# PSUM bank assignment for the modulated-linear prologue of a fused modulated-linear plus GRU kernel

A Trainium2 kernel in raw Bass, reviewed for correctness before it was run.

## The reference

~~~python
import numpy as np
import jax
import jax.numpy as jnp
def _softmax(x, axis=-1):
    return jax.nn.softmax(x, axis=axis)
def _gelu(x):
    return jax.nn.gelu(x, approximate=True)
def _silu(x):
    return jax.nn.silu(x)
def _sigmoid(x):
    return jax.nn.sigmoid(x)
def _layernorm(x, axis=-1, eps=1e-05):
    m = jnp.mean(x, axis=axis, keepdims=True)
    v = jnp.var(x, axis=axis, keepdims=True)
    return (x - m) / jnp.sqrt(v + eps)
def _scatter_add(tgt, idx, src, axis=0):
    return tgt.at[idx].add(src)
def _segment_sum(src, seg, n):
    return jax.ops.segment_sum(src, seg, n)
kernel_name = 'mk_cond_resid_d2_seqx_r4_0b37c4'
def setup_inputs(seed: int=0):
    np.random.seed(seed)
    _w = jnp.asarray
    def _rec_inputs():
        import jax
        import jax.numpy as jnp
        _rk = jax.random.key(seed)
        x = -0.000125 + 0.9999 * jax.random.normal(jax.random.fold_in(_rk, 1), (8, 256, 256), jnp.float32)
        _lenS = 256 - jax.random.randint(jax.random.fold_in(_rk, 7), (8,), 0, max(1, 256 // 4) + 1, jnp.int32)
        _lenS2 = 256 - jax.random.randint(jax.random.fold_in(_rk, 8), (8,), 0, max(1, 256 // 4) + 1, jnp.int32)
        cond_1024 = 0.00513981 + 1.0024 * jax.random.normal(jax.random.fold_in(_rk, 11), (8, 256), jnp.float32)
        return (x, cond_1024)
    x, cond_1024 = _rec_inputs()
    def _L0_cond_setup():
        import jax, jax.numpy as jnp
        import numpy as np
        IN_FEATURES = 256
        OUT_FEATURES = 256
        BATCH = 32
        SEQ = 256
        EPS = 1e-08
        key = jax.random.key(seed)
        k1, k2, k3 = jax.random.split(key, 3)
        Efou = jax.random.normal(k1, (BATCH, SEQ, IN_FEATURES), dtype=jnp.float32)
        y = jax.random.normal(k2, (BATCH, IN_FEATURES), dtype=jnp.float32)
        weight = jax.random.normal(k3, (IN_FEATURES, OUT_FEATURES), dtype=jnp.float32)
        return {'Efou': Efou, 'y': y, 'weight': weight}
    _L0_cond_all = _L0_cond_setup()
    _L0_cond_in = {k: v for k, v in _L0_cond_all.items() if k in ('weight',)}
    del _L0_cond_all
    def _L1_cond_setup():
        import jax, jax.numpy as jnp
        import numpy as np
        B, T, C = (64, 128, 256)
        key = jax.random.key(seed)
        ks = jax.random.split(key, 17)
        s_in = 1.0 / np.sqrt(C)
        def lin(kw, kb, fan_in):
            s = 1.0 / np.sqrt(fan_in)
            W = jax.random.uniform(kw, (C, fan_in), jnp.float32, -s, s)
            b = jax.random.uniform(kb, (C,), jnp.float32, -s, s)
            return (W, b)
        Wxz, bxz = lin(ks[0], ks[1], C)
        Whz, bhz = lin(ks[2], ks[3], C)
        Wxr, bxr = lin(ks[4], ks[5], C)
        Whr, bhr = lin(ks[6], ks[7], C)
        Wxh, bxh = lin(ks[8], ks[9], C)
        Whh, bhh = lin(ks[10], ks[11], C)
        Whq, bhq = lin(ks[12], ks[13], C)
        X = jax.random.normal(ks[14], (B, T, C), jnp.float32)
        h0 = jax.random.normal(ks[15], (B, C), jnp.float32)
        return {'X': X, 'h0': h0, 'Wxz': Wxz, 'bxz': bxz, 'Whz': Whz, 'bhz': bhz, 'Wxr': Wxr, 'bxr': bxr, 'Whr': Whr, 'bhr': bhr, 'Wxh': Wxh, 'bxh': bxh, 'Whh': Whh, 'bhh': bhh, 'Whq': Whq, 'bhq': bhq}
    _L1_cond_all = _L1_cond_setup()
    _L1_cond_in = {k: v for k, v in _L1_cond_all.items() if k in ('Wxz', 'bxz', 'Whz', 'bhz', 'Wxr', 'bxr', 'Whr', 'bhr', 'Wxh', 'bxh', 'Whh', 'bhh', 'Whq', 'bhq')}
    del _L1_cond_all
    return {'x': x, 'cond_1024': cond_1024, 'L0_cond_weight': _L0_cond_in['weight'], 'L1_cond_Wxz': _L1_cond_in['Wxz'], 'L1_cond_bxz': _L1_cond_in['bxz'], 'L1_cond_Whz': _L1_cond_in['Whz'], 'L1_cond_bhz': _L1_cond_in['bhz'], 'L1_cond_Wxr': _L1_cond_in['Wxr'], 'L1_cond_bxr': _L1_cond_in['bxr'], 'L1_cond_Whr': _L1_cond_in['Whr'], 'L1_cond_bhr': _L1_cond_in['bhr'], 'L1_cond_Wxh': _L1_cond_in['Wxh'], 'L1_cond_bxh': _L1_cond_in['bxh'], 'L1_cond_Whh': _L1_cond_in['Whh'], 'L1_cond_bhh': _L1_cond_in['bhh'], 'L1_cond_Whq': _L1_cond_in['Whq'], 'L1_cond_bhq': _L1_cond_in['bhq']}
def reference(x, cond_1024, L0_cond_weight, L1_cond_Wxz, L1_cond_bxz, L1_cond_Whz, L1_cond_bhz, L1_cond_Wxr, L1_cond_bxr, L1_cond_Whr, L1_cond_bhr, L1_cond_Wxh, L1_cond_bxh, L1_cond_Whh, L1_cond_bhh, L1_cond_Whq, L1_cond_bhq):
    import jax
    import jax.numpy as jnp
    def _L0_cond_ref(Efou, y, weight):
        import jax, jax.numpy as jnp
        import numpy as np
        IN_FEATURES = 256
        OUT_FEATURES = 256
        BATCH = 32
        SEQ = 256
        EPS = 1e-08
        scale = 1.0 / np.sqrt(np.float32(weight.shape[0]))
        ys = y * scale
        d = jax.lax.rsqrt(jnp.einsum('bi,io->bo', ys * ys, weight * weight) + EPS)
        out = jnp.einsum('bsi,io->bso', Efou * ys[:, None, :], weight) * d[:, None, :]
        return out
    def _L1_cond_ref(X, h0, Wxz, bxz, Whz, bhz, Wxr, bxr, Whr, bhr, Wxh, bxh, Whh, bhh, Whq, bhq):
        import jax, jax.numpy as jnp
        import numpy as np
        B, T, C = (64, 128, 256)
        Xz = jnp.einsum('btc,hc->tbh', X, Wxz) + bxz
        Xr = jnp.einsum('btc,hc->tbh', X, Wxr) + bxr
        Xh = jnp.einsum('btc,hc->tbh', X, Wxh) + bxh
        def step(H, xs):
            xz, xr, xh = xs
            Z = jax.nn.sigmoid(xz + H @ Whz.T + bhz)
            R = jax.nn.sigmoid(xr + H @ Whr.T + bhr)
            H_tilda = jnp.tanh(xh + R * H @ Whh.T + bhh)
            H_new = Z * H + (1.0 - Z) * H_tilda
            Y = H_new @ Whq.T + bhq
            return (H_new, Y)
        _, Ys = jax.lax.scan(step, h0, (Xz, Xr, Xh))
        return jnp.transpose(Ys, (1, 0, 2))
    x = x + _L0_cond_ref(x, cond_1024, L0_cond_weight)
    x = x + _L1_cond_ref(x, cond_1024, L1_cond_Wxz, L1_cond_bxz, L1_cond_Whz, L1_cond_bhz, L1_cond_Wxr, L1_cond_bxr, L1_cond_Whr, L1_cond_bhr, L1_cond_Wxh, L1_cond_bxh, L1_cond_Whh, L1_cond_bhh, L1_cond_Whq, L1_cond_bhq)
    return x
_drawn_inputs = setup_inputs
def setup_inputs(seed=0):
    import zlib
    import numpy as np
    out = dict(_drawn_inputs(seed))
    spreads = {}
    factors = {'L1_cond_bxz': 25.497,
     'L1_cond_Whz': 3.857,
     'L1_cond_bhz': 27.414,
     'L1_cond_Wxr': 21.502,
     'L1_cond_bxr': 64.0,
     'L1_cond_Whr': 50.116,
     'L1_cond_bhr': 64.0,
     'L1_cond_bxh': 5.111,
     'L1_cond_bhh': 5.653}
    for name, (base, spread) in spreads.items():
        noise = np.random.default_rng([zlib.crc32(name.encode()), seed]).standard_normal(out[name].shape)
        drawn = base * np.exp(spread * noise) if base else spread * noise
        out[name] = jnp.asarray(drawn.astype(out[name].dtype))
    for name, factor in factors.items():
        out[name] = (out[name] * factor).astype(out[name].dtype)
    return out
~~~

## The kernel before

This version failed with a data race:

~~~text
PsumBankConflict: PSUM bank conflict (core 0): PE WRITE(z_bank) and the earlier DVE READ(z_bank) both use PSUM bank 4, partitions 0-31, and nothing orders them: the earlier instruction is DVE instruction #22 and engine PE is only synchronized with DVE instructions through #19. Two engines may not access one 2048-byte PSUM bank within the same 32-partition quadrant at the same time, reads included and whether or not their bytes overlap (here partitions 0-127 on DVE and 0-127 on PE): the bank is one single-ported RAM per partition and the hardware does not arbitrate. On trn2 the NEFF runs to completion and NRT reports TRAINIUM_NC_ERROR_TYPE_PSUM_COLLISION (NRT_EXEC_COMPLETED_WITH_ERR, code 1004), a colliding read can return corrupted data and a colliding Activation or DVE write is mostly dropped; measured for every pairing of a PE write, an Activation read or write and a DVE read or write in one block, clean across quadrants and across banks. Order the two with a semaphore wait, or put them on different banks. (neuron-cc's scheduler fences such pairs, in a pass concourse does not run; Tile serializes the accesses to each PSUM bank.)
Prior Instruction I-602 : DVE TensorTensor wait:S[linp_ready]>=2 out=[dt.float32@lin_set+512:[[4096, 128], [1, 512]]] in=[dt.float32@z_bank_set:[[512, 128], [1, 512]], dt.float32@d_set:[[16, 128], [0, 64], [1, 8]]] op=AluOpType.mult 
[cut]
~~~

~~~python
import concourse.bass as bass
from concourse import mybir
from contextlib import ExitStack
def modulated_linear_then_gru(
    nc: bass.Bass,
    x_cm: bass.AP,
    cond_cm: bass.AP,
    w_mod_cm: bass.AP,
    w_in_cm: bass.AP,
    w_rec_cm: bass.AP,
    w_out_cm: bass.AP,
    gate_bias: bass.AP,
    out_bias: bass.AP,
    out: bass.AP,
):
    fp32 = mybir.dt.float32
    bf16 = mybir.dt.bfloat16
    ALU = mybir.AluOpType
    ACT = mybir.ActivationFunctionType
    P = 128
    KC = x_cm.shape[1]
    C = P * KC
    B = cond_cm.shape[2]
    T = x_cm.shape[2] // B
    BLOCK = 16
    BC = BLOCK * B
    BODY = 2 * BLOCK
    ITERS = T // BODY
    NB = T // BLOCK
    GROUPS = 4
    GC = T * B // GROUPS
    PARTS = 3
    R, Z, G = 0, 1, 2
    EPS = 1e-8
    SCALE = float(C) ** -0.5
    ctx = ExitStack()
    with ctx:
        def sb(name, shape, dt=fp32):
            return ctx.enter_context(nc.sbuf_tensor(name, shape, dt))
        def pb(name):
            return ctx.enter_context(nc.psum_tensor(name, [P, 512], fp32))
        def sem(name):
            return ctx.enter_context(nc.semaphore(name))
        x = sb("x", [P, KC, T * B])
        x1 = sb("x1", [P, KC, (1 + NB + 1) * BC])
        cond = sb("cond", [P, KC, B])
        w_mod = sb("w_mod", [P, KC, C])
        w_in = sb("w_in", [P, 3, KC, C])
        w_rec = sb("w_rec", [P, 3, KC, C])
        w_rec_rest = sb("w_rec_rest", [P, 3, KC, C])
        w_rec_rest2 = sb("w_rec_rest2", [P, 3, KC, C])
        w_in_rest = sb("w_in_rest", [P, 3, KC, C])
        w_in_rest2 = sb("w_in_rest2", [P, 3, KC, C])
        w_out_rest = sb("w_out_rest", [P, KC, C])
        w_out_rest2 = sb("w_out_rest2", [P, KC, C])
        x1_rest = sb("x1_rest", [P, KC, (1 + NB + 1) * BC])
        x1_rest2 = sb("x1_rest2", [P, KC, (1 + NB + 1) * BC])
        w_part = [sb(f"w_part{i}", [P, 3, KC, C], bf16) for i in range(PARTS)]
        w_out = sb("w_out", [P, KC, C])
        bq = sb("bq", [P, KC])
        gate_bx_bh = sb("gate_bx_bh", [P, 2, 3, KC])
        bias = sb("bias", [P, 3, KC])
        z_in = sb("z_in", [P, 2, KC, BLOCK, B])
        ys = sb("ys", [P, KC, B])
        ys_sq = sb("ys_sq", [P, KC, B])
        w_mod_sq = sb("w_mod_sq", [P, KC, C])
        d_sq = sb("d_sq", [P, KC, B])
        minus_half = sb("minus_half", [P, KC, B])
        d = sb("d", [P, KC, B])
        xs = sb("xs", [P, KC, T, B])
        lin = sb("lin", [P, KC, T, B])
        PART = 3 * B
        hidden = sb("hidden", [P, KC, BODY, PARTS * PART])
        r_hidden = sb("r_hidden", [P, KC, PARTS, B])
        r_gate = sb("r_gate", [P, KC, B])
        z_sum = sb("z_sum", [P, KC, B])
        z_pre = sb("z_pre", [P, KC, B])
        scan_mul = sb("scan_mul", [P, KC, PART])
        result = sb("result", [P, 2, KC, BC])
        def high(words):
            return words.bitcast(bf16).rearrange(
                {2: "p (c two) -> p c two", 3: "p k (c two) -> p k c two",
                 4: "p g k (c two) -> p g k c two"}[len(words.shape)], two=2)[..., 1]
        hidden_bf = hidden[:, :, :, :].bitcast(bf16)
        r_hidden_bf = r_hidden[:, :, :, :].rearrange("p k g b -> p k (g b)").bitcast(bf16)
        every_chunk = slice(0, KC)
        def h_word(k, slot, part=0):
            return hidden[:, k, slot, PART * part + 2:PART * (part + 1):3]
        def h_parts(k, slot, lo, hi):
            return hidden_bf[:, k, slot, 2 * PART * lo + 5:2 * PART * hi:6]
        def rh_parts(k, lo, hi):
            return r_hidden_bf[:, k, 2 * B * lo + 1:2 * B * hi:2]
        chunk_bank = [[pb(f"chunk_bank{p}{k}") for k in range(KC)] for p in range(2)]
        z_bank = pb("z_bank")
        z_rec_bank = pb("z_rec_bank")
        y_bank = pb("y_bank")
        lin_bank = [chunk_bank[1], [z_bank, y_bank]]
        def pre(parity, gate, m, lo, hi):
            if gate == Z:
                return z_bank[:, m * BC + lo * B:m * BC + hi * B]
            at = 0 if gate == R else BC
            return chunk_bank[parity][m][:, at + lo * B:at + hi * B]
        ld_cond, ld_wmod, ld_bias, ld_bq = sem("ld_cond"), sem("ld_wmod"), sem("ld_bias"), sem("ld_bq")
        ld_x = [sem(f"ld_x{i}") for i in range(GROUPS)]
        ld_win, ld_wrec, ld_wout = sem("ld_win"), sem("ld_wrec"), sem("ld_wout")
        dve_step = sem("dve_step")
        ys_ready = sem("ys_ready")
        wsq_ready = sem("wsq_ready")
        dsq_ready = sem("dsq_ready")
        d_sq_ready = sem("d_sq_ready")
        exponent_ready = sem("exponent_ready")
        d_ready = sem("d_ready")
        bias_ready = sem("bias_ready")
        in0_ready = sem("in0_ready")
        hidden_clear = sem("hidden_clear")
        part_ready = sem("part_ready")
        rest_ready = sem("rest_ready")
        bulk_rest = sem("bulk_rest")
        bulk_parts = sem("bulk_parts")
        x1_own = sem("x1_own")
        x1_parts = sem("x1_parts")
        z_ready = sem("z_ready")
        xs_ready = sem("xs_ready")
        linp_ready = sem("linp_ready")
        lin_ready = sem("lin_ready")
        x1_ready = sem("x1_ready")
        y_ready = sem("y_ready")
        res_ready = sem("res_ready")
        stored = [sem(f"stored{q}") for q in range(2)]
        pre_r = [sem(f"pre_r{k}") for k in range(KC)]
        rec_z = sem("rec_z")
        pre_g = [sem(f"pre_g{k}") for k in range(KC)]
        r_ready = [sem(f"r_ready{k}") for k in range(KC)]
        g_ready = [sem(f"g_ready{k}") for k in range(KC)]
        rh_ready = [sem(f"rh_ready{k}") for k in range(KC)]
        rh_rest = sem("rh_rest")
        rh_rest2 = sem("rh_rest2")
        z_summed = sem("z_summed")
        pre_z = sem("pre_z")
        h_ready = [sem(f"h_ready{k}") for k in range(KC)]
        h_rest = [sem(f"h_rest{k}") for k in range(KC)]
        h_rest2 = sem("h_rest2")
        block = ctx.enter_context(nc.Block())
        @block.sync
        def _(sp):
            sp.dma_start(cond[:, :, :], cond_cm).then_inc(ld_cond, 16)
            for q in range(2):
                sp.sem_inc(stored[q], 16)
            for k in range(KC):
                sp.sem_inc(g_ready[k], 1)
            sp.dma_start(x[:, :, 0:GC], x_cm[:, :, 0:GC]).then_inc(ld_x[0], 16)
            sp.dma_start(w_rec[:, :, :, :], w_rec_cm).then_inc(ld_wrec, 16)
            for i in range(1, GROUPS):
                at = slice(i * GC, (i + 1) * GC)
                sp.dma_start(x[:, :, at], x_cm[:, :, at]).then_inc(ld_x[i], 16)
            sp.dma_start(w_out[:, :, :], w_out_cm).then_inc(ld_wout, 16)
            def store(n, parity):
                sp.wait_ge(res_ready, (n + 1) * KC)
                sp.dma_start(out[:, :, bass.ds(n * BC, BC)], result[:, 1 - parity, :, :]
                             ).then_inc(stored[1 - parity], 16)
            with sp.Fori(0, ITERS) as it:
                for p in range(2):
                    store(it * 2 + p, p)
            store(NB, 0)
            sp.wait_ge(stored[0], 16 + 16 * ITERS)
            sp.wait_ge(stored[1], 16 + 16 * (ITERS + 1))
        @block.gpsimd
        def _(pool):
            nc.gpsimd.memset(minus_half[:, :, :], -0.5).then_inc(exponent_ready, 1)
            nc.gpsimd.memset(x1[:, :, 0:BC], 0.0)
            nc.gpsimd.memset(hidden[:, :, BLOCK:BODY - 1, 2::3], 0.0).then_inc(hidden_clear, 1)
            nc.gpsimd.memset(x1[:, :, (1 + NB) * BC:], 0.0).then_inc(x1_ready, 1)
            pool.wait_ge(exponent_ready, 1)
            pool.wait_ge(d_sq_ready, 1)
            nc.gpsimd.tensor_tensor(d[:, :, :], d_sq[:, :, :], minus_half[:, :, :], ALU.pow).then_inc(d_ready, 1)
            def split_weight(w, rest, rest2, nth):
                nc.gpsimd.tensor_tensor(rest[...], w[...], high(w[...]), ALU.subtract).then_inc(bulk_rest, 1)
                pool.wait_ge(bulk_rest, nth)
                nc.gpsimd.tensor_tensor(rest2[...], rest[...], high(rest[...]), ALU.subtract).then_inc(bulk_parts, 1)
            for i in range(GROUPS):
                pool.wait_ge(lin_ready, i + 1)
                for k in range(KC):
                    add = nc.gpsimd.tensor_tensor(
                        x1[:, k, BC + i * GC:BC + (i + 1) * GC],
                        lin[:, k, :, :].rearrange("p t b -> p (t b)")[:, i * GC:(i + 1) * GC],
                        x[:, k, i * GC:(i + 1) * GC], ALU.add)
                add.then_inc(x1_ready, 1)
                if i == 0:
                    pool.wait_ge(ld_wout, 16)
                    split_weight(w_out, w_out_rest, w_out_rest2, 1)
                if i == 1:
                    pool.wait_ge(ld_win, 16)
                    split_weight(w_in, w_in_rest, w_in_rest2, 2)
            pool.wait_ge(x1_ready, 1 + GROUPS)
            with pool.Fori(0, NB) as n:
                cols = bass.ds((n + 1) * BC, BC)
                nc.gpsimd.tensor_tensor(x1_rest[:, :, cols], x1[:, :, cols], high(x1[:, :, :])[:, :, cols],
                                        ALU.subtract).then_inc(x1_own, 1)
                pool.wait_ge(x1_own, n + 1)
                nc.gpsimd.tensor_tensor(x1_rest2[:, :, cols], x1_rest[:, :, cols], high(x1_rest[:, :, :])[:, :, cols],
                                        ALU.subtract).then_inc(x1_parts, 1)
        @block.scalar
        def _(act):
            act.dma_start(w_mod[:, :, :], w_mod_cm).then_inc(ld_wmod, 16)
            act.dma_start(gate_bx_bh[:, :, :, :], gate_bias).then_inc(ld_bias, 16)
            act.dma_start(w_in[:, :, :, :], w_in_cm).then_inc(ld_win, 16)
            act.dma_start(bq[:, :], out_bias).then_inc(ld_bq, 16)
            act.wait_ge(ld_wrec, 16)
            nc.scalar.activation(w_part[0][:, :, :, :], high(w_rec[:, :, :, :]), ACT.Copy)
            act.wait_ge(rest_ready, 1)
            nc.scalar.activation(w_part[1][:, :, :, :], high(w_rec_rest[:, :, :, :]), ACT.Copy)
            act.wait_ge(rest_ready, 2)
            nc.scalar.activation(w_part[2][:, :, :, :], high(w_rec_rest2[:, :, :, :]), ACT.Copy
                                 ).then_inc(part_ready, 1)
            act.wait_ge(bias_ready, 1)
            with act.Fori(0, ITERS) as it:
                for s in range(BODY):
                    t = it * BODY + s
                    p, j = s // BLOCK, s % BLOCK
                    for k in range(KC):
                        act.wait_ge(pre_r[k], t + 1)
                        nc.scalar.activation(r_gate[:, k, :], pre(p, R, k, j, j + 1),
                                             ACT.Sigmoid, bias=bias[:, R, k:k + 1]).then_inc(r_ready[k], 1)
                    act.wait_ge(pre_z, t + 1)
                    nc.scalar.activation(scan_mul[:, :, 2::3], z_pre[:, :, :], ACT.Sigmoid, scale=-1.0)
                    for k in range(KC):
                        act.wait_ge(pre_g[k], t + 1)
                        nc.scalar.activation(hidden[:, k, (s - 1) % BODY, 3:3 + PART:3], pre(p, G, k, j, j + 1),
                                             ACT.Tanh, bias=bias[:, G, k:k + 1]).then_inc(g_ready[k], 1)
        @block.vector
        def _(dve):
            done = [0]
            def own(ins):
                done[0] += 1
                ins.then_inc(dve_step, 1)
                dve.wait_ge(dve_step, done[0])
            def split_h(slot, t1):
                for k in range(KC):
                    dve.wait_ge(h_ready[k], t1)
                    nc.vector.tensor_tensor(h_word(k, slot, 1), h_word(k, slot), h_parts(k, slot, 0, 1), ALU.subtract
                                            ).then_inc(h_rest[k], 1)
                dve.wait_ge(h_rest[1], t1)
                nc.vector.tensor_tensor(h_word(every_chunk, slot, 2), h_word(every_chunk, slot, 1),
                                        h_parts(every_chunk, slot, 1, 2), ALU.subtract).then_inc(h_rest2, 1)
                nc.vector.tensor_copy(hidden[:, :, slot, 4:4 + PART:3], h_word(every_chunk, slot))
            dve.wait_ge(ld_cond, 16)
            own(nc.vector.tensor_scalar(ys[:, :, :], cond[:, :, :], SCALE, None, ALU.mult))
            nc.vector.tensor_tensor(ys_sq[:, :, :], ys[:, :, :], ys[:, :, :], ALU.mult).then_inc(ys_ready, 1)
            dve.wait_ge(ld_wmod, 16)
            nc.vector.tensor_tensor(w_mod_sq[:, :, :], w_mod[:, :, :], w_mod[:, :, :], ALU.mult).then_inc(wsq_ready, 1)
            def scale_x(i):
                dve.wait_ge(ld_x[i], 16)
                steps = slice(i * T // GROUPS, (i + 1) * T // GROUPS)
                for k in range(KC):
                    mul = nc.vector.tensor_tensor(
                        xs[:, k, steps, :], x[:, k, i * GC:(i + 1) * GC].rearrange("p (t b) -> p t b", b=B),
                        ys[:, k, :].unsqueeze(1).to_broadcast([P, T // GROUPS, B]), ALU.mult)
                mul.then_inc(xs_ready, 1)
            def modulate(i):
                dve.wait_ge(linp_ready, i + 1)
                steps = slice(i * T // GROUPS, (i + 1) * T // GROUPS)
                for k in range(KC):
                    mul = nc.vector.tensor_tensor(
                        lin[:, k, steps, :], lin_bank[i % 2][k][:, :].rearrange("p (t b) -> p t b", b=B),
                        d[:, k, :].unsqueeze(1).to_broadcast([P, T // GROUPS, B]), ALU.mult)
                mul.then_inc(lin_ready, 1)
            scale_x(0)
            dve.wait_ge(ld_bias, 16)
            own(nc.vector.tensor_tensor(bias[:, :, :], gate_bx_bh[:, 0, :, :], gate_bx_bh[:, 1, :, :], ALU.add))
            nc.vector.memset(scan_mul[:, :, 0::3], 0.0)
            nc.vector.memset(scan_mul[:, :, 1::3], -1.0).then_inc(bias_ready, 1)
            for k in range(KC):
                nc.vector.tensor_copy(h_word(k, BODY - 1), cond[:, k, :]).then_inc(h_ready[k], 1)
            dve.wait_ge(dsq_ready, 1)
            nc.vector.tensor_scalar(d_sq[:, :, :], z_rec_bank[:, 0:KC * B].rearrange("p (k b) -> p k b", k=KC),
                                    EPS, None, ALU.add).then_inc(d_sq_ready, 1)
            split_h(BODY - 1, 1)
            for i in range(1, GROUPS):
                scale_x(i)
                if i == 1:
                    dve.wait_ge(d_ready, 1)
                modulate(i - 1)
                if i == 2:
                    dve.wait_ge(ld_wrec, 16)
                    nc.vector.tensor_tensor(w_rec_rest[:, :, :, :], w_rec[:, :, :, :], high(w_rec[:, :, :, :]),
                                            ALU.subtract).then_inc(rest_ready, 1)
            modulate(GROUPS - 1)
            dve.wait_ge(rest_ready, 1)
            nc.vector.tensor_tensor(w_rec_rest2[:, :, :, :], w_rec_rest[:, :, :, :], high(w_rec_rest[:, :, :, :]),
                                    ALU.subtract).then_inc(rest_ready, 1)
            def take_z(parity, m):
                nc.vector.tensor_scalar(z_in[:, parity, m, :, :].rearrange("p s b -> p (s b)"), z_bank[:, m * BC:(m + 1) * BC],
                                        bias[:, Z, m:m + 1], None, ALU.add)
            dve.wait_ge(in0_ready, 1)
            for m in range(KC):
                take_z(0, m)
            dve.wait_ge(ld_bq, 16)
            def finish(it, n, parity, k):
                if k == 0:
                    dve.wait_ge(stored[1 - parity], it * 16 + 16)
                nc.vector.scalar_tensor_tensor(
                    out=result[:, 1 - parity, k, :], in0=y_bank[:, k * BC:(k + 1) * BC], scalar=bq[:, k:k + 1],
                    in1=x1[:, k, bass.ds(n * BC, BC)], op0=ALU.add, op1=ALU.add).then_inc(res_ready, 1)
            with dve.Fori(0, ITERS) as it:
                for s in range(BODY):
                    t = it * BODY + s
                    p, j = s // BLOCK, s % BLOCK
                    n = it * 2 + p
                    before = (s - 1) % BODY
                    for k in range(KC):
                        dve.wait_ge(r_ready[k], t + 1)
                        nc.vector.tensor_tensor(r_hidden[:, k, 0, :], r_gate[:, k, :], h_word(k, before),
                                                ALU.mult).then_inc(rh_ready[k], 1)
                    dve.wait_ge(rh_ready[1], t + 1)
                    nc.vector.tensor_tensor(r_hidden[:, :, 1, :], r_hidden[:, :, 0, :],
                                            r_hidden_bf[:, :, 1:2 * B:2], ALU.subtract).then_inc(rh_rest, 1)
                    dve.wait_ge(rec_z, t + 1)
                    nc.vector.tensor_reduce(
                        z_sum[:, :, :],
                        z_rec_bank[:, 0:KC * PARTS * B].rearrange("p (m g b) -> p m b g", m=KC, g=PARTS),
                        axis=mybir.AxisListType.X, op=ALU.add).then_inc(z_summed, 1)
                    dve.wait_ge(rh_rest, t + 1)
                    nc.vector.tensor_tensor(r_hidden[:, :, 2, :], r_hidden[:, :, 1, :],
                                            r_hidden_bf[:, :, 2 * B + 1:4 * B:2], ALU.subtract).then_inc(rh_rest2, 1)
                    dve.wait_ge(z_summed, t + 1)
                    nc.vector.tensor_tensor(
                        z_pre[:, :, :], z_sum[:, :, :],
                        z_in[:, p, :, j, :],
                        ALU.add).then_inc(pre_z, 1)
                    if j in (5, 6):
                        if j == 5:
                            dve.wait_ge(y_ready, n + 1)
                        finish(it, n, p, j - 5)
                    if j in (9, 10):
                        if j == 9:
                            dve.wait_ge(z_ready, n + 1)
                        take_z(1 - p, j - 9)
                    for k in range(KC):
                        dve.wait_ge(g_ready[k], t + 2)
                        nc.vector.tensor_tensor_scan(hidden[:, k, s, 0:PART], scan_mul[:, k, :],
                                                     hidden[:, k, before, 2:2 + PART], 0.0, ALU.mult, ALU.add
                                                     ).then_inc(h_ready[k], 1)
                    split_h(s, t + 2)
            dve.wait_ge(y_ready, NB + 1)
            for k in range(KC):
                finish(ITERS, NB, 0, k)
        @block.tensor
        def _(pe):
            def product(cols, w, m, moving, first):
                for k in range(KC):
                    mm = nc.tensor.matmul(cols, w[:, k, m * P:(m + 1) * P], moving(k),
                                          start=(first and k == 0), stop=True, skip_group_check=True)
                return mm
            def in_tile(n, parity, gate, m, k):
                first = k == 0 and (gate == R or (gate == Z and m == 0))
                return nc.tensor.matmul(pre(parity, gate, m, 0, BLOCK), w_in[:, gate, k, m * P:(m + 1) * P],
                                        x1[:, k, bass.ds((n + 1) * BC, BC)],
                                        start=first, stop=True, skip_group_check=True)
            def out_tile(parity, m, k):
                return nc.tensor.matmul(y_bank[:, m * BC:(m + 1) * BC], w_out[:, k, m * P:(m + 1) * P],
                                        h_word(k, slice(parity * BLOCK, (parity + 1) * BLOCK)),
                                        start=(m == 0 and k == 0), stop=True, skip_group_check=True)
            PRODUCTS = ((0, 0), (1, 0), (2, 0), (0, 1), (1, 1), (0, 2))
            W_IN = [high(w[:, :, :, :]) for w in (w_in, w_in_rest, w_in_rest2)]
            X1 = [high(x[:, :, :]) for x in (x1, x1_rest, x1_rest2)]
            W_OUT = [high(w[:, :, :]) for w in (w_out, w_out_rest, w_out_rest2)]
            BULK = [("out", None, m, k, i) for m in range(KC) for k in range(KC) for i in range(6)] + \
                [("in", gate, m, k, i) for gate in (Z, R, G) for m in range(KC) for k in range(KC) for i in range(6)]
            def bulk(at, n, p):
                what, gate, m, k, i = BULK[at]
                wp, part = PRODUCTS[i]
                cols = slice(m * P, (m + 1) * P)
                first = k == 0 and i == 0
                last = k == KC - 1 and m == KC - 1 and i == 5
                if what == "out":
                    mm = nc.tensor.matmul(y_bank[:, m * BC:(m + 1) * BC], W_OUT[wp][:, k, cols],
                                          h_parts(k, slice((1 - p) * BLOCK, (2 - p) * BLOCK), part, part + 1),
                                          start=(first and m == 0), stop=True, skip_group_check=True)
                    if last:
                        mm.then_inc(y_ready, 1)
                else:
                    if gate == Z and first and m == 0:
                        pe.wait_ge(x1_parts, n + 1)
                    mm = nc.tensor.matmul(pre(1 - p, gate, m, 0, BLOCK), W_IN[wp][:, gate, k, cols],
                                          X1[part][:, k, bass.ds((n + 1 + 1) * BC, BC)],
                                          start=first and (gate == R or (gate == Z and m == 0)),
                                          stop=True, skip_group_check=True)
                    if gate == Z and last:
                        mm.then_inc(z_ready, 1)
            def rec(cols, gate, m, k, wp, moving, first=False):
                return nc.tensor.matmul(cols, w_part[wp][:, gate, k, m * P:(m + 1) * P], moving,
                                        start=first, stop=True, skip_group_check=True)
            pe.wait_ge(ys_ready, 1)
            pe.wait_ge(wsq_ready, 1)
            for m in range(KC):
                mm = product(z_rec_bank[:, m * B:(m + 1) * B], w_mod_sq, m, lambda k: ys_sq[:, k, :], m == 0)
            mm.then_inc(dsq_ready, 1)
            pe.wait_ge(ld_wmod, 16)
            for i in range(GROUPS):
                pe.wait_ge(xs_ready, i + 1)
                if i >= 2:
                    pe.wait_ge(lin_ready, i - 1)
                for m in range(KC):
                    mm = product(lin_bank[i % 2][m][:, :], w_mod, m,
                                 lambda k: xs[:, k, i * T // GROUPS:(i + 1) * T // GROUPS, :]
                                 .rearrange("p t b -> p (t b)"), True)
                mm.then_inc(linp_ready, 1)
                if i == 1:
                    pe.wait_ge(ld_win, 16)
                    pe.wait_ge(x1_ready, 2)
                    for gate in (R, Z, G):
                        for m in range(KC):
                            for k in range(KC):
                                mm = in_tile(0, 0, gate, m, k)
                    mm.then_inc(in0_ready, 1)
            pe.wait_ge(lin_ready, GROUPS)
            pe.wait_ge(part_ready, 1)
            pe.wait_ge(bulk_parts, 2)
            pe.wait_ge(hidden_clear, 1)
            FIRST_PART = ((0, 0), (0, 1), (1, 0), (1, 1))
            with pe.Fori(0, ITERS) as it:
                for s in range(BODY):
                    t = it * BODY + s
                    p, j = s // BLOCK, s % BLOCK
                    n = it * 2 + p
                    before = (s - 1) % BODY
                    def gate_products(gate, parts, done, ready, bank1_read, rest, rest2):
                        for k, m in FIRST_PART:
                            if m == 0:
                                pe.wait_ge(ready[k], t + 1)
                            elif k == 0:
                                pe.wait_ge(bank1_read, t + 1)
                            for wp in range(PARTS):
                                rec(pre(p, gate, m, j, j + 1), gate, m, k, wp, parts(k, 0, 1))
                        def second(m, k):
                            for wp in range(2):
                                rec(pre(p, gate, m, j, j + 1), gate, m, k, wp, parts(k, 1, 2))
                        def third(m):
                            for k in range(KC):
                                mm = rec(pre(p, gate, m, j, j + 1), gate, m, k, 0, parts(k, 2, 3))
                            mm.then_inc(done[m], 1)
                        for k in range(KC):
                            if k < len(rest):
                                pe.wait_ge(rest[k], t + 1)
                            second(0, k)
                        second(1, 0)
                        pe.wait_ge(rest2, t + 1)
                        third(0)
                        second(1, 1)
                        third(1)
                    gate_products(R, lambda k, lo, hi: h_parts(k, before, lo, hi), pre_r, h_ready, g_ready[1],
                                  h_rest, h_rest2)
                    for m in range(KC):
                        for k in range(KC):
                            for wp in range(3):
                                mm = rec(z_rec_bank[:, m * PARTS * B:(m + 1) * PARTS * B], Z, m, k, wp,
                                         h_parts(k, before, 0, PARTS), m == 0 and k == 0 and wp == 0)
                    mm.then_inc(rec_z, 1)
                    bulk(6 * j, n, p)
                    gate_products(G, rh_parts, pre_g, rh_ready, r_ready[1], [rh_rest], rh_rest2)
                    for i in range(1, 6):
                        bulk(6 * j + i, n, p)
            for k in range(KC):
                pe.wait_ge(h_ready[k], T + 1)
            pe.wait_ge(res_ready, KC * NB)
            for m in range(KC):
                for k in range(KC):
                    mm = out_tile(1, m, k)
            mm.then_inc(y_ready, 1)
def kernel(**inputs):
    import numpy as np
    import concourse.bacc as bacc
    from concourse.bass_utils import run_bass_kernel_spmd
    def channel_major(a):
        return np.ascontiguousarray(np.asarray(a).T.reshape(-1, 128, a.shape[0]).transpose(1, 0, 2))
    x = np.asarray(inputs["x"])
    nb, nt, nch = x.shape
    w = {g: (inputs[f"L1_cond_Wx{g}"], inputs[f"L1_cond_Wh{g}"]) for g in "rzh"}
    arrays = {
        "x_cm": channel_major(x.transpose(1, 0, 2).reshape(nt * nb, nch)),
        "cond_cm": channel_major(inputs["cond_1024"]),
        "w_mod_cm": channel_major(np.asarray(inputs["L0_cond_weight"]).T),
        "w_in_cm": np.ascontiguousarray(np.stack([channel_major(w[g][0]) for g in "rzh"], 1)),
        "w_rec_cm": np.ascontiguousarray(np.stack([channel_major(w[g][1]) for g in "rzh"], 1)),
        "w_out_cm": channel_major(inputs["L1_cond_Whq"]),
        "gate_bias": np.ascontiguousarray(np.stack(
            [[inputs[f"L1_cond_b{a}{g}"].reshape(-1, 128) for g in "rzh"] for a in "xh"]).transpose(3, 0, 1, 2)),
        "out_bias": np.ascontiguousarray(np.asarray(inputs["L1_cond_bhq"]).reshape(-1, 128).T),
    }
    nc = bacc.Bacc("TRN2", target_bir_lowering=False, num_devices=1)
    args = [nc.dram_tensor(k, a.shape, mybir.dt.from_np(a.dtype), kind="ExternalInput").ap() for k, a in arrays.items()]
    out = nc.dram_tensor("out_cm", (128, nch // 128, (nt + 16) * nb), mybir.dt.from_np(x.dtype), kind="ExternalOutput").ap()
    modulated_linear_then_gru(nc, *args, out)
    got = run_bass_kernel_spmd(nc, [arrays], core_ids=[0]).results[0]["out_cm"]
    return np.ascontiguousarray(got[:, :, 16 * nb:].reshape(128, nch // 128, nt, nb).transpose(3, 2, 1, 0).reshape(nb, nt, nch))
~~~

## The change

The kernel computes a style-modulated linear layer with a residual. It then runs a 256-step GRU over the result, using three-way bf16 splits of weights, state and inputs to keep fp32 accuracy on the tensor engine. The change moves one of the four prologue scratch banks from `z_bank` to `z_rec_bank`. The block-0 input projections for the update gate can then be written to `z_bank` while the vector engine still evacuates the second linear group.

~~~diff
--- before.py
+++ after.py
@@ -93,9 +93,9 @@
         chunk_bank = [[pb(f"chunk_bank{p}{k}") for k in range(KC)] for p in range(2)]
         z_bank = pb("z_bank")
         z_rec_bank = pb("z_rec_bank")
         y_bank = pb("y_bank")
-        lin_bank = [chunk_bank[1], [z_bank, y_bank]]
+        lin_bank = [chunk_bank[1], [z_rec_bank, y_bank]]
         def pre(parity, gate, m, lo, hi):
             if gate == Z:
                 return z_bank[:, m * BC + lo * B:m * BC + hi * B]
             at = 0 if gate == R else BC
~~~

## The check

The check is the build for the chip, then a run in the instruction-level simulator with its race detector on. The run must end, and the outputs must be finite and agree with the reference within bounds. The ways it can end:

A. it passes
B. a data race: two accesses to the same memory (SBUF, PSUM or DRAM) that nothing orders, a PSUM bank conflict among them
C. a semaphore race: a wait that different increments can meet, or an increment or clear that is not ordered with a wait and can change what the wait sees
D. deadlock or hang: instructions wait on each other for ever, whether the build finds the cycle, the simulator stops, or the run times out
E. NaN or inf turns up in an output or on the way
F. wrong values: finite, but they differ from the reference by more than the check allows
G. a read of memory that was never written or still holds another tile's data, or an access out of bounds
H. the build refuses the kernel: no space, an operand or instruction that the hardware rules do not allow, or a check of the builder such as low-precision accumulation
I. the chip stops the program with an error

## The review, before the run

Sizes: KC=2, B=8, T=256, BC=128, NB=16, ITERS=8, GC=512.

**The changed bank.** `z_rec_bank` now has three users.
- The demodulation sums are written by PE and read by DVE into `d_sq`. PE next writes the bank in group 1, behind `pe.wait_ge(xs_ready, i + 1)` = 2. That increment comes from `scale_x(1)`, which DVE issues after the `d_sq` read. Ordered.
- Group 3 rewrites it behind `lin_ready` >= 2, so `modulate(1)` has finished. Ordered.
- The recurrence writes it after `pe.wait_ge(lin_ready, GROUPS)`, so `modulate(3)` has finished. Ordered.

The first Z product of each step carries start, which clears the written bits of the whole bank (the Trainium skill, "PSUM — Partial Sum Buffer"). Old linear data therefore cannot be accumulated into columns 0:48. `z_bank` is now first written by `in_tile`, so the reported conflict is gone.

**Recurrence banks.**
- R writes to bank 0 wait for `h_ready[0]`, which follows the tanh read. Writes to bank 1 wait for `g_ready[1]`, with SP's initial increment covering t=0.
- G writes wait for `rh_ready[0]` and `r_ready[1]`.
- `y_bank` is filled at j=0..3 and read at j=5,6. `z_bank` is filled at j=4..7 and read at j=9,10. Both reads have semaphores.
- `z_rec_bank` is reduced before the scan that releases the next step.

**Hidden state.** The scan triple (0, -1, 1-Z) over (h, g, h) gives h + (1-Z)(g-h), which is correct. ACT's words 3::3 and PE's high halves of words 2::3 are disjoint. Slots 16..30 are zeroed and `hidden_clear` is waited on.

**Stores.** `stored[1]` reaches 16+16·9 and `stored[0]` reaches 16+16·8, both matching the final waits. 17 blocks × 128 = 2176 columns fit `out_cm`. SBUF use is about 180 KiB per partition, and PSUM uses seven banks.

**Least trusted: the split of `x1` for the bulk input products.** Pool runs `with pool.Fori(0, NB) as n` over `cols = bass.ds((n + 1) * BC, BC)`. It fills column blocks 1..16 of `x1_rest` and `x1_rest2`, with one `x1_parts` increment per block. During block n, PE reads `X1[part][:, k, bass.ds((n + 1 + 1) * BC, BC)]`, which is column block n+2. It does so after `pe.wait_ge(x1_parts, n + 1)`, which guarantees only blocks 1..n+1. The wait is one short on every trip.

With numbers: at n=0, j=4, `bulk(24)` waits for `x1_parts` >= 1. `bulk(27)` has product (0,1) and reads `x1_rest` columns 256..383. Pool writes those in its iteration n=1, whose completion is `x1_parts` = 2. No other wait in the PE loop reaches Pool: `bulk_parts` and `hidden_clear` belong to earlier Pool instructions, and DVE's last acquire from Pool is `d_ready`. Pool is probably ahead in time, but nothing orders the pair. A detector that credits a wait only with the increments it requires reports this SBUF read against the Pool write.

If the detector instead credited the semaphore's current value, the run would reach n=15. There PE reads column block 17 of `x1_rest`. `x1` is zeroed there by a memset, but `x1_rest` and `x1_rest2` are never written there. Either route fails. Pool columns at `(n + 2) * BC` would fit both the wait and the range, since block 1 is handled in fp32 by `in_tile`.

**Other checks.** `x1` itself (part 0) is safe, because Pool waits for `x1_ready` >= 5 before the loop. Weight splits are covered by `bulk_parts` >= 2 and `part_ready`. There is no wait cycle: PE's `x1_ready` >= 2 needs only `modulate(0)`, whose inputs are already issued.

Chances: A 5%, B 70%, C 2%, D 2%, E 13%, F 2%, G 4%, H 1%, I 1%.

Forecast: B.

## The result

The version failed with a data race.

~~~text
RaceCondition: Single-core race (core 0)
READ(x1_rest) without proper synchronization with prior op WRITE(x1_rest) which is Pool instruction #25, but this READ is only synchronized with Pool instructions through #24.
Prior Instruction I-131 :  PL TensorTensor out=[dt.float32@x1_rest_set:R[Pool_tmp_148][[4608, 128], [2304, 2], [1, 128]]] in=[dt.float32@x1_set:R[Pool_tmp_138][[4608, 128], [2304, 2], [1, 128]], dt.bfloat16@x1_set:R[Pool_tmp_146][[9216, 128], [4608, 2], [2, 128]]] op=AluOpType.subtract  update:S[x1_own]++1
Current Instruction I-1951 :  PE Matmult out=[dt.float32@z_bank_set:[[512, 128], [1, 128]]] in=[dt.bfloat16@x1_rest_set:R[PE_tmp_1949][[9216, 128], [2, 128]], dt.bfloat16@w_in_set+1025:[[3072, 128], [2, 128]]] start_tensor_calc=False stop_tensor_calc=True tile_size=(128, 128) tile_position=(0, 0) 
~~~

## The repair

A later version passed the same check. Against the failing version:

~~~diff
--- before.py
+++ after.py
@@ -193,7 +193,7 @@
                     split_weight(w_in, w_in_rest, w_in_rest2, 2)
             pool.wait_ge(x1_ready, 1 + GROUPS)
             with pool.Fori(0, NB) as n:
-                cols = bass.ds((n + 1) * BC, BC)
+                cols = bass.ds((n + 2) * BC, BC)
                 nc.gpsimd.tensor_tensor(x1_rest[:, :, cols], x1[:, :, cols], high(x1[:, :, :])[:, :, cols],
                                         ALU.subtract).then_inc(x1_own, 1)
                 pool.wait_ge(x1_own, n + 1)
~~~

## Why

**The fault.** Pool splits `x1` into rest parts in a loop of NB = 16 trips. Before the repair the columns were `cols = bass.ds((n + 1) * BC, BC)`, so trip n fills block n+1 of `x1_rest` and `x1_rest2`. Its last instruction does `.then_inc(x1_parts, 1)`, so `x1_parts` = v means blocks 1..v are complete.

The consumer is `bulk` on PE. It waits `pe.wait_ge(x1_parts, n + 1)` and then reads `X1[part][:, k, bass.ds((n + 1 + 1) * BC, BC)]`, which is block n+2. The wait covers blocks 1..n+1, so it is one block short on every trip.

**How the message arises.** The matmul in the message can be placed in `BULK`. Its output is `z_bank` at offset 0, so gate Z and m = 0. Its weight operand is `w_in_set+1025` in bf16 elements. Gate Z starts at 512 fp32 words, which is 1024 bf16 elements, plus one for the high half, so this is `w_in` with k = 0.

Its moving operand is `x1_rest`, so part 1. The pair (0, 1) is entry 3 of `PRODUCTS`, and the Z products start at entry 24. The instruction is therefore `bulk(27)`, the first Z product in code order that reads `x1_rest`. It is issued at j = 4, three entries after the `x1_parts` wait in `bulk(24)`.

The prior instruction is a subtract writing `x1_rest` with `update:S[x1_own]++1`, the first of the two instructions in Pool's loop. The tool says PE is ordered through Pool #24 and that the write is #25. This fits the code: the wait ends at the `x1_rest2` instruction of one trip, and the next compute instruction is the `x1_rest` write of the following trip. The message does not name the loop trip.

No other wait in PE's loop reaches that write. `bulk_parts` and `hidden_clear` come from Pool instructions before the loop. DVE's last wait on Pool is `d_ready`, also earlier.

**What the earlier edit did.** Moving a linear group's bank from `z_bank` to `z_rec_bank` concerns the earlier PSUM conflict, which did not come back in this run. It does not touch the split of `x1`. The offset between wait and read was already in the version before, which stopped first at the bank conflict.

**The repair.** One line changes: `cols = bass.ds((n + 2) * BC, BC)`. Trip n now fills block n+2, so `x1_parts` >= n+1 covers blocks 2..n+2, exactly what `bulk` reads. This is a cure: the count now stands for the data consumed.

It loses nothing at the low end, because nothing reads block 1 of `x1_rest` or `x1_rest2`: `in_tile` takes block 1 from `x1` itself. At the high end, trip 15 fills block 17, the last of 1 + NB + 1 = 18. Its source is zeroed by `memset(x1[:, :, (1 + NB) * BC:], 0.0)`, and that memset is ordered by `pool.wait_ge(x1_ready, 1 + GROUPS)`. So the rest parts of block 17, which were never written before the repair, are now written before `bulk` reads them at n = 15. The later version passed the check.

**Not settled.** Raising the wait to n + 2 alone would never be met at n = 15, since only 16 increments exist (not run). Whether the simulator would have objected to the unwritten block 17 had the race not stopped it first is not shown. The values of that last trip feed only gate inputs that no step consumes.

## On a chip

The missing order is real on a chip: the Trainium skill, "Trainium Architecture — The Big Picture", says engines run in parallel and are ordered only through semaphores, so PE could read a block of `x1_rest` before Pool has written it and compute wrong gate inputs without any error. Whether it would happen depends on timing that nothing above measures; by the code Pool's loop waits only on itself and may well run ahead of the recurrence. The unwritten block 17 of the rest parts would be read in any case, but no step uses the results.

## The review in hindsight

The review was right and named the matmul in the message, though the message does not confirm the trip it gave, n = 0. The deciding step was to translate the semaphore count into blocks: it set `x1_parts` >= n+1, meaning blocks 1..n+1, against a read of block n+2. It then counted to `bulk(27)` with product (0,1). It also closed the other routes from PE back to Pool, and its suggested columns are the repair.

One claim of the review was not followed further. For the alternative in which the detector credits more than the wait requires, it wrote "Either route fails". It did not follow the result of that read further: the write at n = 15 goes to `z_in` parity 0, and the loop ends before any step reads it. NaN in an output would not follow. A stop on the read of the unwritten block remains possible but is not shown.

## What to carry to other kernels

For every counted semaphore between a producer loop and a consumer loop, write down which block count v guarantees and which block the consumer reads after waiting for v. Where a consumer works one block ahead, check that the producer's index or the wait is shifted to match, or that some other wait covers the block it reads. Check the first and last trips as well: a block the producer now skips must have no reader, the shifted index must stay inside the buffer, and the count must be reachable. When an edit removes one reported fault, recheck the unchanged lines too, since the earlier stop may have hidden another.
